# A change to a kernel

A Trainium2 kernel in raw Bass. Each change is traced through the code before it is run; then its result is given, and at the end why.

## The inputs

From the reference program:

~~~python
kernel_name = 'mk_xattn_ffn_d1_seqx_r4_0aba3b'
~~~

The reference program's inputs, by name, type and shape:

~~~text
x: float32 [32, 128, 256]
ctx_1024: float32 [32, 128, 256]
L0_xattn_Wq: float32 [256, 256]
L0_xattn_bq: float32 [256]
L0_xattn_Wk: float32 [256, 256]
L0_xattn_bk: float32 [256]
L0_xattn_Wv: float32 [256, 256]
L0_xattn_bv: float32 [256]
L0_xattn_Wd: float32 [256, 256]
L0_xattn_bd: float32 [256]
L0_ffn_w_red: float32 [256, 16]
L0_ffn_wg: float32 [8, 16]
L0_ffn_W1: float32 [8, 256, 512]
L0_ffn_b1: float32 [8, 512]
L0_ffn_W2: float32 [8, 512, 256]
L0_ffn_b2: float32 [8, 256]
~~~

## The kernel

This version passes the check below. Parts that the changes do not touch are left out, as marked.

~~~python
import concourse.bass as bass
from concourse import mybir
from contextlib import ExitStack
P = 128
C = 256
NH = 16
HD = C // NH
NT = 32
NTOK = NT * P
NE = 8
HID = 512
NG = 16
KC = C // P
KH = HID // P
MIX = 3
NS = NT + NE - 1 - MIX
NSP = NS + 1
NL = NE + 1
EXT = C + NL
NB_ = EXT
RS = EXT + 1
ROW = EXT + 2
RX = ROW
EPS = 1e-5
W1W = KC * HID + KH
NB = P // NH
NC_ = NB // 2
NG_ = NH
W3 = 3 * HD
XR = 14
XC = 4
CR = 5
RB = 6
YR = 4
LAGSB = 4
NH2 = NT // 2
R1 = 20
NH1 = R1 // 2
S1 = (R1 * P - NE * (P - 1)) // P + 1
S2 = NS - S1
S2P = S2 + 1
WHOLE = S2 - MIX
UNITS = WHOLE + 2 * MIX
HALF = P // 2
MIX_AT = NS - 3 - MIX
FAR = 64.0 * P
ROUND = 1.5 * 2.0 ** 23 * P
LAST = NT + 9
FIRST = NT + 2
HOLD = NT - CR
ROUTE = R1 + 7
SLOTS_AT = {t: (t - FIRST,) for t in range(FIRST, LAST + 1)}
NEXT = LAST + 1 - FIRST
MATRIX_AT = (21, 23, 25, 27, 27, 29, 29, 31, 31, 32, 32, 33, 33, 33, 34, 34)
B2_IN = 35
B2_PARTS = 2
STEADY = FIRST + 2
FILLS = {7: 16, 32: 6, 33: 6, 35: 6}
FILLS_ROWS = 8
SECOND_AT = NEXT + 6
INVERSE_IN = (NEXT + 3, NEXT + 4)
ROWS_FIRST = 2
DOUBLE = 3
TAKEN_BY_SCALAR = (6, 7, 8, 9, 10, 11)
SCORES_AT = NEXT + 1
LATE_UP = {NEXT - 1: (1,), NEXT: (3,), NEXT + 1: (5,), NEXT + 2: (7,), NEXT + 3: (9,), NEXT + 4: (11,)}
LATE_TURNED = {NEXT - 1: (2,), NEXT: (4,), NEXT + 1: (6,), NEXT + 2: (8,), NEXT + 3: (10,), NEXT + 5: (13,)}
BLOCKS_STEADY, BLOCKS_ROUTING, BLOCKS_DRAIN = 3, 4, 2
SELR = NH2 + 2
PIECES = (("gsub", R1), ("rv_a", 5), ("rv_a", 10), ("rv_a", 13), ("texp_a", 1), ("selk_a", 1), ("taken_a", 1))
SEMS = ("ld_xx ld_cc ld_x0 ld_x1 ld_x2 ld_c0 ld_c1 st_q0 st_q1 ld_q0 ld_q1 st_r0 st_r1 st_r2 st_r3 st_r4 ld_wq ld_wkv ld_wd ld_wo ld_g ld_gr ld_gt ld_b ld_bd "
        "ld_bc ld_w1 ld_w2 ld_b2 filled ident iotas const cp mask4 pad0 nmax gpow ctr0 ctr gmm gate gx gxs "
        "wqs wTq gsq nr2 wide qq kv kvad qad xb kx pad qk mx lsub exp sm rsm norm tr_a axv axs pvo oT wd x2 nb gm gsub "
        "scaled score st0 va0 va1 ve rs oh cnt rv selr selp selk invmm texp idg ids ig isc yo yb "
        "oh_a cnt_a cnt_r rv_a selr_a selp_a selk_a invmm_a texp_a idg_a taken_a "
        "gat0 gat1 gat2 gat3 gat4 gat5 xg sca0 sca1 sca2 sca3 w1s w1a gT gsum rsc up hid htr second gtr gel down").split()
def live(t):
    return 0 <= t < NT
def slotted(s):
    return 0 <= s < NS
def mixed(s):
    return MIX_AT <= s < MIX_AT + MIX
def column(s):
    return s if s < MIX_AT else s + NS - MIX_AT - MIX if mixed(s) else s - MIX
def units(s):
    return [S1 + WHOLE + 2 * (s - MIX_AT) + h for h in range(2)] if mixed(s) else [column(s)]
def build(nc, x, xc, wkvT, wqT, wdT, Wd, bkvq, bd, bd_col, w_redT, wgT_in, wg, W1b, W2, b2, out):
    f32, bf16, i32 = mybir.dt.float32, mybir.dt.bfloat16, mybir.dt.int32
    ALU, ACT, AX = mybir.AluOpType, mybir.ActivationFunctionType, mybir.AxisListType.X
    qkv_scr = nc.dram_tensor("qkv_scr", [NT // 2, P, NH, 2, W3], f32, kind="Internal").ap()
    row_scr = nc.dram_tensor("row_scr", [NTOK, ROW], f32, kind="Internal").ap()
    es = ExitStack()
    with es:
        def sb(name, shape, dt=f32):
            return es.enter_context(nc.sbuf_tensor(name, shape, dt))
        S = {n: es.enter_context(nc.semaphore(n)) for n in SEMS}
# ... lines 97 to 111 left out
        tri = sb("tri", [P, P], bf16)
        io_e = sb("io_e", [P, NT, NE])
        io_m = sb("io_m", [P, NE, NT])
        io_r = sb("io_r", [P, P, NT // 2], bf16)
        io_k = sb("io_k", [P, NSP, NT // 2], bf16)
# ... lines 117 to 138 left out
        oT = sb("oT", [P, KC, P])
# ... lines 140 to 146 left out
        glog = sb("glog", [P, NT, NE])
        gsc = sb("gsc", [P, CR, NE])
        def bank(name):
            return es.enter_context(nc.psum_tensor(name, [P, 512], f32))
        bT, bQ, bKV, bO, bY, bA, bL, bX = (bank(n) for n in ("bT", "bQ", "bKV", "bO", "bY", "bA", "bL", "bX"))
        lg = bL[:, 0:C].rearrange("p (g j) -> p g j", g=NH)
        pr = bX[:, 0:C]
        def fl(t):
            return t[:, :, :].rearrange("p a b -> p (a b)")
# ... lines 156 to 169 left out
        oh = sb("oh", [P, NT, NE], bf16)
# ... lines 171 to 175 left out
        def early(o, *shape):
            t = r0[:, o:o + (shape[0] if len(shape) == 1 else shape[0] * shape[1])]
            return t if len(shape) == 1 else t.rearrange("p (a b) -> p a b", b=shape[1])
        def late(o, *shape):
            t = x1[:, o:o + (shape[0] if len(shape) == 1 else shape[0] * shape[1])]
            return t if len(shape) == 1 else t.rearrange("p (a b) -> p a b", b=shape[1])
        selr_a = [r0[:, 768 * k:768 * (k + 1)].bitcast(bf16)[:, 0:P * NH1].rearrange("p (r n) -> p r n", r=P)
                  for k in range(2)]
        selk_a = [r0[:, 1536 + 320 * k:1856 + 320 * k].bitcast(bf16)[:, 0:3 * S1 * NH1]
                  .rearrange("p (w k n) -> p w k n", w=3, k=S1) for k in range(2)]
        key_a, top_a, inc_a, gtm_a = early(2176, R1, NE), early(2368, R1), early(2400, NE, R1), early(2592, NE, R1)
        pre_a = early(2176, NE, R1)
        full, finc, fexc, pinc, pexc = (early(2784 + 8 * k, NE) for k in range(5))
        exc_a, slot_a, lim_a = early(2824, NE, R1), early(3016, NE, R1), early(3208, NE, R1)
# ... lines 190 to 198 left out
        both, inc2 = late(2240, 2 * NE), late(2256, 2 * NE)
# ... lines 200 to 222 left out
        def spread(in_):
            return in_.unsqueeze(2).broadcast_to((P, NG_, NC_, HD))
        def quarter(t):
            return t.rearrange("p (g c i) -> p g c i", g=NG_, c=NC_)
        mask_k = mask4[:, :].unsqueeze(1).unsqueeze(3).broadcast_to((P, NG_, NC_, HD))
        def sync_setup(eng):
            eng.dma_start(wT[:, :, 2 * C:3 * C], wqT).then_inc(S["ld_wq"], 16)
            eng.dma_start(wT[:, :, 0:2 * C], wkvT).then_inc(S["ld_wkv"], 16)
            eng.dma_start(bqkv[:, :, :].rearrange("p k c -> p (k c)"), bkvq.broadcast_to((P, 3 * C))
                          ).then_inc(S["ld_b"], 16)
        def sync_setup_output(eng):
            eng.dma_start(wst, Wd.rearrange("(a p) c -> p a c", p=P)).then_inc(S["ld_wo"], 16)
            eng.dma_start(wD[:, :, 0:C], wdT).then_inc(S["ld_wd"], 16)
            eng.dma_start(bdb[:, 0:C], bd.rearrange("(o n) -> o n", o=1).broadcast_to((P, C))).then_inc(S["ld_bd"], 16)
            eng.dma_start(bdm, bd_col).then_inc(S["ld_bc"], 16)
        def expert(eng, m):
            n = m % NE
            if m < NE:
                eng.dma_start(w1b[:, n, :], W1b[n]).then_inc(S["ld_w1"], 16)
            else:
                eng.dma_start(w2[:, n * KH * C:(n + 1) * KH * C], W2[n]).then_inc(S["ld_w2"], 16)
        def sync_x(eng, n):
            if n < NT:
                if n >= XR:
                    eng.wait_ge(S["x2"], n - XR + 2)
                eng.dma_start(xt[:, n % XR:n % XR + 2, 0:C], x[n // 2]).then_inc(S[f"ld_x{n // 2 % 3}"], 16)
        def sync_xc(eng, c):
            if c < NT:
                if c >= XC:
                    eng.wait_ge(S["qq"], c - XC + 2)
                eng.dma_start(xcT[:, c % XC:c % XC + 2, :, :], xc[c // 2]).then_inc(S[f"ld_c{c // 2 % 2}"], 16)
        def sync_inputs(eng):
            eng.wait_ge(S["ld_xx"], 16)
            sync_xc(eng, 2)
            sync_x(eng, 2)
            eng.wait_ge(S["ld_x0"], 16)
            sync_setup_output(eng)
            sync_x(eng, 4)
        def sync_row(eng, g):
            if live(g):
                eng.wait_ge(S["nb"], g + 1)
                eng.wait_ge(S["score"], g + 1)
                eng.dma_start(row_scr[g * P:(g + 1) * P, :], cat[g % CR][:, 0:ROW]).then_inc(S[f"st_r{g % CR}"], 16)
        def sync_matrices(eng, t):
            for m in range(2 * NE):
                if MATRIX_AT[m] == t:
                    expert(eng, m)
# ... lines 270 to 336 left out
        def pool_norm(eng):
            eng.wait_ge(S["filled"], 2)
            eng.wait_ge(S["nmax"], 1)
            eng.tensor_tensor(nri[:, :], nrm[:, :], half8[:, :], ALU.pow).then_inc(S["gpow"], 1)
        def pool_context(eng, a):
            if live(a):
                if a == 0:
                    eng.wait_ge(S["ld_cc"], 16)
                else:
                    eng.wait_ge(S[f"ld_c{a // 2 % 2}"], (a // 4 + 1) * 16)
                if a > 1:
                    eng.wait_ge(S["kv"], a - 1)
                for k in range(KC):
                    i_ = eng.tensor_copy(cp[a % 2][:, k, :].rearrange("p (e c h g) -> p e c h g", e=2, c=NC_, h=2),
                                         xcT[:, a % XC, KC + k, :].rearrange("p (h c e g) -> p e c h g", e=2, c=NC_, h=2))
                i_.then_inc(S["cp"], 1)
# ... lines 353 to 365 left out
        def pool_attention(eng):
            for t in range(-1, LAST + 1):
# ... lines 368 to 374 left out
                if live(n) or live(d):
                    if live(n):
                        eng.wait_ge(S["va0"], n + 1)
                    if live(d):
                        eng.wait_ge(S["va1"], d + 1)
                    eng.tensor_scalar(ve[:, :], va[:, 1:3], EPS, None, ALU.add).then_inc(S["ve"], 1)
                    eng.wait_ge(S["ve"], t + 2)
                    eng.tensor_tensor(cat[d % CR][:, RS:RX + 1], ve[:, :], half2[:, :], ALU.pow).then_inc(S["rs"], 1)
# ... lines 383 to 399 left out
                if live(w):
                    eng.wait_ge(S["gm"], w + 1)
                    eng.tensor_scalar(glog[:, w, :], cat[w % CR][:, C:C + NE], gm[:, :], None,
                                      ALU.add).then_inc(S["gsub"], 1)
                for s in SLOTS_AT.get(t, ()):
                    if s > 0:
                        pool_ffn(eng, s)
        def pool_ffn(eng, s):
# ... lines 408 to 412 left out
            if slotted(c):
                k = c % YR
                if c >= YR:
                    eng.wait_ge(S[f"sca{k}"], c // YR * 16)
                eng.tensor_copy(isc[k][:, :], (idg if c < S1 else ids)[:, column(c):column(c) + 1]).then_inc(S["isc"], 1)
                eng.wait_ge(S["isc"], c + 1)
                eng.wait_ge(S["yo"], c + 1)
# ... lines 420 to 447 left out
        def pool_end(eng):
            for k in range(YR):
                eng.wait_ge(S[f"sca{k}"], len(range(k, NS, YR)) * 16)
        def vector_setup(eng):
# ... lines 452 to 461 left out
            eng.wait_ge(S["nr2"], 1)
            eng.tensor_scalar(nrm[:, :], nr2[:, :], 1e-8, None, ALU.max).then_inc(S["nmax"], 1)
            eng.wait_ge(S["wqs"], 1)
            eng.tensor_tensor(wT[:, :, 2 * C:3 * C], wT[:, :, 2 * C:3 * C],
                              bX[:, 0:C].unsqueeze(1).broadcast_to((P, KC, C)), ALU.add).then_inc(S["wTq"], 1)
            eng.wait_ge(S["ld_gr"], 16)
            eng.tensor_reduce(wsum[:, :], wrT, AX, ALU.add, negate=True).then_inc(S["ctr0"], 1)
            eng.wait_ge(S["ctr0"], 1)
            eng.scalar_tensor_tensor(wrc[0:NG, :, :].rearrange("p a c -> p (a c)"), wsum[:, :].broadcast_to((NG, C)),
# ... lines 471 to 476 left out
            eng.tensor_tensor(gate[:, :, 0:NE], bY[:, C:C + KC * NE].rearrange("p (a e) -> p a e", a=KC),
                              nri[:, :].unsqueeze(1).broadcast_to((P, KC, NE)), ALU.mult).then_inc(S["gate"], 1)
        def shared(s1):
            return s1 + 7 < STEADY
        def blocks(s1):
            if not shared(s1):
                return 0
            return BLOCKS_DRAIN if s1 + 7 >= FIRST else BLOCKS_ROUTING if s1 + 7 >= ROUTE else BLOCKS_STEADY
        def by_vector(s1):
            return sum(1 for s in range(s1 + 1) if blocks(s) < NC_)
        def by_scalar(s1):
            return sum(1 for s in range(s1 + 1) if blocks(s) > 0)
        def expand(eng, s1):
            b = blocks(s1)
            if b < NC_:
                eng.wait_ge(S["tr_a"], s1 + 1)
                if s1 > 0:
                    eng.wait_ge(S["pvo"], s1)
                else:
                    eng.wait_ge(S["mask4"], 1)
                eng.tensor_tensor(quarter(ax[:, :])[:, :, b:, :],
                                  bA[:, 0:C].rearrange("p (g i) -> p g i", g=NG_).unsqueeze(2)
                                  .broadcast_to((P, NG_, NC_ - b, HD)),
                                  mask4[:, b:].unsqueeze(1).unsqueeze(3).broadcast_to((P, NG_, NC_ - b, HD)),
                                  ALU.mult).then_inc(S["axv"], 1)
        def normed(eng, s0):
            eng.wait_ge(S["exp"], s0 + 1)
            eng.tensor_reduce(sm[:, :].rearrange("p (r c) -> p r c", c=NC_),
                              pr.rearrange("p (r j c) -> p r c j", j=NH, c=NC_), AX, ALU.add).then_inc(S["sm"], 1)
            eng.wait_ge(S["sm"], s0 + 1)
            eng.reciprocal(rsm[:, :], sm[:, :]).then_inc(S["rsm"], 1)
            if s0 > 1:
                eng.wait_ge(S["tr_a"], s0 - 1)
            eng.wait_ge(S["rsm"], s0 + 1)
            eng.tensor_tensor(a2[s0 % 2][:, :].rearrange("p (r j c) -> p r j c", j=NH, c=NC_),
                              pr.rearrange("p (r j c) -> p r j c", j=NH, c=NC_),
                              rsm[:, :].rearrange("p (r c) -> p r c", c=NC_).unsqueeze(2)
                              .broadcast_to((P, NC_, NH, NC_)), ALU.mult).then_inc(S["norm"], 1)
        def vector_stats(eng, n):
            if n == 0:
                eng.wait_ge(S["ld_xx"], 16)
            elif n == 1:
                eng.wait_ge(S["ld_x0"], 16)
            else:
                eng.wait_ge(S[f"ld_x{n // 2 % 3}"], (n // 6 + 1) * 16)
            if n > 0:
                eng.wait_ge(S["va0"], n)
            eng.bn_stats(stat[:, :], xt[:, n % XR, 0:C]).then_inc(S["st0"], 1)
            if n > 0:
                eng.wait_ge(S["rs"], n)
            eng.wait_ge(S["st0"], n + 1)
            eng.bn_aggr(va[:, 0:3:2], stat[:, :]).then_inc(S["va0"], 1)
        def vector_kv(eng, a):
            eng.wait_ge(S["kv"], a + 1)
            if a == 0:
                eng.wait_ge(S["ld_b"], 16)
            if a > 3:
                eng.wait_ge(S[f"st_q{a // 2 % 2}"], a // 4 * 16)
            eng.tensor_tensor(record(a)[:, 0:3:2, :, :], bKV[:, :].rearrange("p (w x c) -> p w x c", w=2, c=HD),
                              bqkv[:, 0:2, :].rearrange("p w (x c) -> p w x c", c=HD), ALU.add).then_inc(S["kvad"], 1)
        def vector_q(eng, a):
            eng.wait_ge(S["qq"], a + 1)
            eng.wait_ge(S["rs"], a + 1)
            eng.scalar_tensor_tensor(record(a)[:, 1, :, :], bQ[:, 0:C].rearrange("p (x c) -> p x c", c=HD),
                                     cat[(a - 10) % CR][:, RX:RX + 1],
                                     bqkv[:, 2, :].rearrange("p (x c) -> p x c", c=HD), ALU.mult, ALU.add)
            if a >= XR:
                eng.wait_ge(S["x2"], a - XR + 1)
            eng.tensor_copy(xt[:, a % XR, C:EXT], bQ[:, C:EXT]).then_inc(S["qad"], 1)
        def vector_attention(eng):
            for t in range(LAST + 1):
# ... lines 548 to 558 left out
                    eng.wait_ge(S["ld_bd"], 16)
                    eng.tensor_copy(bdb[:, C:EXT], bY[:, 304:304 + NL])
                    eng.tensor_copy(wD[:, :, C:EXT], bY[:, 320:320 + KC * NL].rearrange("p (a e) -> p a e", a=KC)
                                    ).then_inc(S["gxs"], 1)
                if live(s0):
                    eng.wait_ge(S["qk"], s0 + 1)
                    eng.tensor_reduce(mx[:, :], lg, AX, ALU.max).then_inc(S["mx"], 1)
                    eng.wait_ge(S["mx"], s0 + 1)
                    eng.tensor_tensor(lg, lg, mx[:, :].unsqueeze(2).broadcast_to((P, NH, NH)),
                                      ALU.subtract).then_inc(S["lsub"], 1)
                if live(s1) and t < STEADY:
                    expand(eng, s1)
                if live(s0) and t <= ROUTE:
                    normed(eng, s0)
                if live(w):
                    eng.wait_ge(S["wd"], w + 1)
                    eng.wait_ge(S["xb"], w + 1)
                    if w >= CR:
                        eng.wait_ge(S[f"st_r{w % CR}"], w // CR * 16)
                    eng.tensor_tensor(cat[w % CR][:, 0:EXT], bY[:, 0:EXT], xt[:, w % XR, :],
                                      ALU.add).then_inc(S["x2"], 1)
                    eng.wait_ge(S["x2"], w + 1)
                    if w > 0:
                        eng.wait_ge(S["gsub"], w)
                    eng.tensor_reduce(gm[:, :], cat[w % CR][:, C:C + NE], AX, ALU.max,
                                      negate=True).then_inc(S["gm"], 1)
                if live(s0) and ROUTE < t < STEADY:
                    normed(eng, s0)
                if t == ROUTE + 1:
                    vector_early(eng, 0)
                if live(a) and t >= 7:
                    vector_kv(eng, a)
                    if live(a + 2):
                        vector_stats(eng, a + 2)
                if ROUTE + 1 < t <= ROUTE + 7:
                    vector_early(eng, t - ROUTE)
                if live(a) and t >= 7:
                    vector_q(eng, a)
                if t == ROUTE + 1:
                    vector_early(eng, 1)
                if live(s0) and t >= STEADY:
                    normed(eng, s0)
                if t == NT + 8:
                    vector_late(eng, 0)
                for s in SLOTS_AT.get(t, ()):
                    if t > NT + 8:
                        vector_slot(eng, s)
                        continue
                    vector_weights(eng, s)
                    if live(s1 + 1) and t + 1 >= STEADY:
                        expand(eng, s1 + 1)
                    vector_turned(eng, s)
                    vector_down(eng, s)
        def record(a):
            return qkv[a // 2 % 2][:, :, a % 2, :].rearrange("p x (w c) -> p w x c", c=HD)
        def vector_early(eng, part):
            def after(i_):
                rv_a[0] += 1
                i_.then_inc(S["rv_a"], 1)
                eng.wait_ge(S["rv_a"], rv_a[0])
            if part == 0:
                eng.wait_ge(S["const"], 1)
                eng.wait_ge(S["wide"], 2)
                eng.wait_ge(S["gsub"], R1)
                after(eng.scalar_tensor_tensor(key_a, glog[:, 0:R1, :], 0.0, io_e[:, 0:R1, :], ALU.is_ge, ALU.mult))
                after(eng.tensor_reduce(top_a, key_a, AX, ALU.max))
                eng.tensor_tensor(oh[:, 0:R1, :], key_a, top_a.unsqueeze(2).broadcast_to((P, R1, NE)),
                                  ALU.is_equal).then_inc(S["oh_a"], 1)
            if part == 1:
                eng.wait_ge(S["cnt_a"], 1)
                after(eng.tensor_tensor_scan(inc_a.rearrange("p e n -> p (e n)"),
                                             seg_a[:, :, :].rearrange("p e n -> p (e n)"),
                                             bY[:, EXT:EXT + NE * R1], 0.0, ALU.mult, ALU.add))
                eng.tensor_copy(pre_a, bA[:, C:C + NE * R1].rearrange("p (e n) -> p e n", e=NE)
                                ).then_inc(S["cnt_r"], 1)
                after(eng.scalar_tensor_tensor(gtm_a, inc_a[:, :, R1 - 1:R1].broadcast_to((P, NE, R1)), 1.0 - P,
                                               io_m[:, :, 0:R1], ALU.add, ALU.is_gt))
                after(eng.tensor_reduce(full, gtm_a, AX, ALU.add))
            if part == 2:
                after(eng.tensor_tensor_scan(finc, one8[:, 0:NE], full, 0.0, ALU.mult, ALU.add))
                after(eng.tensor_tensor(fexc, finc, full, ALU.subtract))
                after(eng.tensor_scalar(pinc, finc, float(P), float(S1 * P), ALU.mult, ALU.min))
                after(eng.scalar_tensor_tensor(exc_a, fexc.unsqueeze(2).broadcast_to((P, NE, R1)), float(P), inc_a,
                                               ALU.mult, ALU.add))
                eng.wait_ge(S["cnt_r"], 1)
                after(eng.tensor_tensor(slot_a, pre_a, exc_a, ALU.add))
            if part == 3:
                after(eng.tensor_tensor(lim_a, pinc.unsqueeze(2).broadcast_to((P, NE, R1)), slot_a, ALU.is_le))
                after(eng.scalar_tensor_tensor(slot_a, lim_a, FAR, slot_a, ALU.mult, ALU.add))
                after(eng.tensor_tensor(slot_a, slot_a, ohe_a, ALU.mult))
            if part == 4:
                after(eng.tensor_reduce(pos_a, slot_a.rearrange("p e n -> p n e"), AX, ALU.add))
                after(eng.tensor_scalar(rnd_a, pos_a, (1.0 - P) / 2, ROUND, ALU.add, ALU.add))
                after(eng.tensor_scalar(posk_a, rnd_a, ROUND, None, ALU.subtract))
                after(eng.tensor_tensor(posr_a, pos_a, posk_a, ALU.subtract))
                after(eng.tensor_tensor(tcmp_a, pinc.unsqueeze(1).broadcast_to((P, S1, NE)),
                                        io_k[:, 0:S1, 0:1].broadcast_to((P, S1, NE)), ALU.is_le))
                after(eng.tensor_reduce(tsum_a, tcmp_a, AX, ALU.add))
                eng.tensor_scalar(texp[:, 0:S1], tsum_a, float(NE - 1), None, ALU.min).then_inc(S["texp_a"], 1)
            if part in (5, 6):
                k = part - 5
                n = slice(k * NH1, (k + 1) * NH1)
                eng.tensor_tensor(selr_a[k], io_r[:, :, 0:NH1], posr_a[:, n].unsqueeze(1)
                                  .broadcast_to((P, P, NH1)), ALU.is_equal).then_inc(S["selr_a"], 1)
                after(eng.tensor_tensor(selk_a[k][:, 0, :, :], io_k[:, 0:S1, 0:NH1],
                                        posk_a[:, n].unsqueeze(1).broadcast_to((P, S1, NH1)), ALU.is_equal))
                eng.tensor_scalar(selk_a[k][:, 1, :, :], selk_a[k][:, 0, :, :], pid[:, :], None,
                                  ALU.mult).then_inc(S["selp_a"], 1)
                eng.tensor_tensor(selk_a[k][:, 2, :, :], selk_a[k][:, 0, :, :],
                                  io_n[:, n].unsqueeze(1).broadcast_to((P, S1, NH1)),
                                  ALU.mult).then_inc(S["selk_a"], 1)
            if part == 6:
                after(eng.tensor_scalar(pexc, fexc, float(P), float(S1 * P), ALU.mult, ALU.min))
                eng.tensor_tensor(taken[:, :], pinc, pexc, ALU.subtract).then_inc(S["taken_a"], 1)
            if part == 7:
                eng.wait_ge(S["invmm_a"], 1)
                after(eng.tensor_scalar(inv2_a, bKV[:, 0:S1], -float(P), None, ALU.add))
                eng.scalar_tensor_tensor(idg[:, 0:S1], bKV[:, S1:2 * S1], float(P), inv2_a, ALU.mult,
                                         ALU.add).then_inc(S["idg_a"], 1)
        def vector_late(eng, part):
            def after(i_):
                rv[0] += 1
                i_.then_inc(S["rv"], 1)
                eng.wait_ge(S["rv"], rv[0])
            if part == 0:
                eng.wait_ge(S["gsub"], NT)
                eng.wait_ge(S["pvo"], NT)
                eng.wait_ge(S["taken_a"], 1)
                after(eng.scalar_tensor_tensor(key, glog[:, R1:NT, :], 0.0, io_e[:, R1:NT, :], ALU.is_ge, ALU.mult))
                after(eng.tensor_reduce(top, key, AX, ALU.max))
                eng.tensor_scalar(far, pos_a, float(S1 * P), FAR, ALU.is_lt, ALU.mult)
                eng.tensor_tensor(oh[:, R1:NT, :], key, top.unsqueeze(2).broadcast_to((P, NT - R1, NE)),
                                  ALU.is_equal).then_inc(S["oh"], 1)
            if part == 1:
                eng.wait_ge(S["cnt"], 1)
                after(eng.tensor_tensor_scan(inc.rearrange("p e n -> p (e n)"),
                                             seg[:, :, :].rearrange("p e n -> p (e n)"),
                                             bA[:, 0:NT * NE], 0.0, ALU.mult, ALU.add))
                after(eng.tensor_tensor(rest, inc[:, :, NT - 1], taken[:, :], ALU.subtract))
                after(eng.scalar_tensor_tensor(gtm, rest.unsqueeze(2).broadcast_to((P, NE, NT)), -float(HALF),
                                               io_m[:, :, :], ALU.add, ALU.is_gt))
            if part == 2:
                after(eng.tensor_reduce(til, gtm, AX, ALU.add))
                after(eng.scalar_tensor_tensor(odd, til, float(P), rest, ALU.mult, ALU.is_lt))
                after(eng.tensor_tensor_scan(inc2, one8[:, :], both, 0.0, ALU.mult, ALU.add))
            if part == 3:
                after(eng.tensor_tensor(texc, tinc, til, ALU.subtract))
                eng.tensor_scalar(over, oinc, -2.0 * MIX, 0.0, ALU.add, ALU.max)
                after(eng.scalar_tensor_tensor(shift, texc, float(P), taken[:, :], ALU.mult, ALU.subtract))
                eng.tensor_tensor(rank, over, oinc, ALU.add)
                after(eng.tensor_tensor(exc, shift.unsqueeze(2).broadcast_to((P, NE, NT)), inc, ALU.add))
                eng.scalar_tensor_tensor(rank, tinc, 2.0, rank, ALU.mult, ALU.add)
                after(eng.tensor_tensor(slot, bY[:, 0:NT * NE].rearrange("p (e n) -> p e n", e=NE), exc, ALU.add))
            if part == 4:
                after(eng.scalar_tensor_tensor(lim, tinc.unsqueeze(2).broadcast_to((P, NE, NT)), float(P), slot,
                                               ALU.mult, ALU.is_le))
                after(eng.tensor_scalar(delta, rank, -float(HALF), float(S2 * P), ALU.mult, ALU.add))
            if part == 5:
                after(eng.tensor_tensor(lim, lim, delta.unsqueeze(2).broadcast_to((P, NE, NT)), ALU.mult))
                after(eng.tensor_tensor(slot, slot, lim, ALU.add))
            if part == 6:
                after(eng.tensor_tensor(slot, slot, ohe, ALU.mult))
            if part == 7:
                after(eng.tensor_reduce(pos, slot.rearrange("p e n -> p n e"), AX, ALU.add))
                after(eng.tensor_tensor(pos[:, 0:R1], pos[:, 0:R1], far, ALU.add))
                after(eng.tensor_scalar(rnd, pos, (1.0 - P) / 2, ROUND, ALU.add, ALU.add))
                after(eng.tensor_scalar(posk, rnd, ROUND, None, ALU.subtract))
                after(eng.tensor_tensor(posr, pos, posk, ALU.subtract))
            if part in (8, 10):
                k = (part - 8) // 2
                n = slice(k * NH2, (k + 1) * NH2)
                after(eng.tensor_tensor(selk[k][:, 0, :, :], io_k[:, 0:S2P, :],
# ... lines 731 to 736 left out
            if part in (9, 11):
                k = (part - 9) // 2
                n = slice(k * NH2, (k + 1) * NH2)
                eng.tensor_tensor(selr[k], io_r[:, :, :], posr[:, n].unsqueeze(1).broadcast_to((P, P, NH2)),
                                  ALU.is_equal).then_inc(S["selr"], 1)
            if part == 12:
                eng.wait_ge(S["invmm"], 1)
                after(eng.tensor_scalar(inv2, bO[:, 0:S2], -float(P), None, ALU.add))
                after(eng.scalar_tensor_tensor(inv, bO[:, S2P:S2P + S2], float(P), inv2, ALU.mult, ALU.add))
                eng.tensor_scalar(idg[:, S1:NS], inv, 0.0, None, ALU.max).then_inc(S["idg"], 1)
                after(eng.tensor_scalar(emp, bO[:, S2P:S2P + S2], 0.0, float(NTOK + P), ALU.is_equal, ALU.mult))
                eng.tensor_tensor(ids[:, S1:NS], emp, inv, ALU.add).then_inc(S["ids"], 1)
            if part == 13:
                eng.scalar_tensor_tensor(unit, tinc, float(P), delta, ALU.mult, ALU.add)
# ... lines 751 to 758 left out
                after(eng.tensor_reduce(tsum, tcmp, AX, ALU.add))
                eng.tensor_scalar(texp[:, S1:S1 + UNITS], tsum, float(NE - 1), None, ALU.min).then_inc(S["texp"], 1)
        def vector_slot(eng, s):
            vector_weights(eng, s)
            for part in LATE_UP.get(s, ()):
                vector_late(eng, part)
            vector_turned(eng, s)
            vector_hidden(eng, s)
            for part in LATE_TURNED.get(s, ()):
                vector_late(eng, part)
            vector_down(eng, s)
            if s == INVERSE_IN[1]:
                vector_late(eng, 12)
        def vector_weights(eng, s):
            n = s - 1
            if n == 0:
                eng.wait_ge(S["texp_a"], 1)
                eng.wait_ge(S["ld_w1"], 16 * NE)
            if n == S1:
# ... lines 778 to 787 left out
        def vector_turned(eng, s):
            n = s - 1
            if slotted(n):
                eng.wait_ge(S["gtr"], n + 1)
                if n > 1:
                    eng.wait_ge(S["up"], n - 1)
                eng.tensor_copy(gT[n % 2][:, :, :], bT[:, 0:C].rearrange("p (a c) -> p a c", a=KC)).then_inc(S["gT"], 1)
        def vector_hidden(eng, s):
            a = s - 2
            if mixed(a):
                eng.wait_ge(S["up"], a + 1)
                eng.wait_ge(S["gel"], a - 1)
                eng.tensor_copy(w1s[a % 2][:, 0:HID], bH[a % 2][:, :]).then_inc(S["hid"], 1)
        def vector_down(eng, s):
            b = s - 3
            if b == 0:
                eng.wait_ge(S["ld_b2"], 16 * B2_PARTS)
            if slotted(b):
                k = b % YR
                eng.tensor_reduce(gsum[b % 2], gr[b % RB][:, C:C + NE], AX, ALU.add).then_inc(S["gsum"], 1)
                eng.wait_ge(S["gsum"], b + 1)
                eng.reciprocal(rsc[b % 2], gsum[b % 2]).then_inc(S["rsc"], 1)
                eng.wait_ge(S["down"], b + 1)
                for h, eb in enumerate(held_v[b]):
                    n = slice(HALF * h, HALF * (h + 1)) if mixed(b) else slice(0, P)
                    i_ = eng.tensor_tensor(yb[b % 2][n, :], bQ[n, 0:C], b2b[n, bass.ds(eb * C, C)], ALU.add)
                i_.then_inc(S["yb"], 1)
                eng.wait_ge(S["yb"], b + 1)
                if b >= YR:
                    eng.wait_ge(S[f"sca{k}"], b // YR * 16)
                eng.wait_ge(S["rsc"], b + 1)
                eng.scalar_tensor_tensor(yo[k], yb[b % 2], rsc[b % 2], gr[b % RB][:, 0:C],
                                         ALU.mult, ALU.add).then_inc(S["yo"], 1)
        def moments(eng, w):
            eng.wait_ge(S["rs"], w + 10)
            eng.activation(junk[:, :], cat[w % CR][:, 0:C], ACT.Square, bias=cat[w % CR][:, EXT - 1:EXT],
                           scale=C ** -0.5, accum_out=va[:, 1:2]).then_inc(S["va1"], 1)
# ... lines 825 to 877 left out
        def scalar_scores(eng):
            eng.wait_ge(S["scaled"], CR)
            for d in range(HOLD, NT):
                eng.activation(cat[d % CR][:, C:C + NE], gsc[:, d - HOLD, :], ACT.Exp).then_inc(S["score"], 1)
                eng.wait_ge(S["score"], d + 1)
        def scalar_pad(eng, z):
            eng.wait_ge(S[f"ld_q{z // 2 % 2}"], (z // 4 + 1) * 32)
            if z > 2:
                eng.wait_ge(S["pvo"], z - 2)
            if z == 0:
                eng.wait_ge(S["pad0"], 1)
            for h in range(2):
                n = slice(64 * h, 64 * (h + 1))
                i_ = eng.activation(pad[n, z % 3, :].rearrange("p (k g h d) -> p k g h d", k=2, g=NG_, h=2)
                                    [:, :, :, h, :], ql[z // 2 % 2][n, :, z % 2, HD:W3]
                                    .rearrange("p g (k d) -> p k g d", k=2), ACT.Copy)
            i_.then_inc(S["pad"], 1)
        def scalar_row(eng, t, d):
            eng.wait_ge(S["rs"], t + 2)
            r = cat[d % CR][:, RS:RS + 1]
            eng.wait_ge(S["gsub"], d + 1)
            if d < HOLD:
                eng.activation(cat[d % CR][:, C:C + NE], glog[:, d, :], ACT.Exp, scale=r).then_inc(S["score"], 1)
            else:
                eng.activation(gsc[:, d - HOLD, :], glog[:, d, :], ACT.Copy, scale=r).then_inc(S["scaled"], 1)
        def scalar_expand(eng, s1):
            eng.wait_ge(S["tr_a"], s1 + 1)
            if blocks(s1) < NC_:
                eng.wait_ge(S["axv"], by_vector(s1))
            if s1 > 0:
                eng.wait_ge(S["pvo"], s1)
            else:
                eng.wait_ge(S["mask4"], 1)
            for b in range(blocks(s1)):
                i_ = eng.activation(quarter(ax[:, :])[:, :, b, :], bA[:, 0:C].rearrange("p (g i) -> p g i", g=NG_),
                                    ACT.Copy, scale=mask4[:, b:b + 1])
            i_.then_inc(S["axs"], 1)
        def scalar_rows(eng, s):
            n = s - 1
            if slotted(n):
                k = n % RB
                eng.wait_ge(S[f"gat{k}"], (n // RB + 1) * 16)
                if n > 1:
                    eng.wait_ge(S["gtr"], n - 1)
                eng.activation(xg[n % 2], gr[k][:, 0:C], ACT.Identity, bias=gr[k][:, NB_:NB_ + 1],
                               scale=gr[k][:, RS:RS + 1]).then_inc(S["xg"], 1)
# ... lines 924 to 939 left out
        def scalar_weights(eng, s):
            n = s - 1
            if n in TAKEN_BY_SCALAR:
                ex = eng.value_load(texp[0:1, n:n + 1], min_val=0, max_val=NE - 1)
                eng.wait_ge(S["gel"], n - 1)
                eng.activation(w1s[n % 2], w1f[:, bass.ds(ex * W1W, W1W)], ACT.Copy).then_inc(S["w1a"], 1)
# ... lines 946 to 965 left out
        def fill(eng, n, bank_=bX):
            for _ in range(n):
                eng.transpose(bank_[:, 0:P], ident[:, :], ident[:, :])
        def tensor_setup(eng):
            eng.wait_ge(S["ident"], 1)
            fill(eng, 16)
            tensor_means(eng)
            fill(eng, 4, bA)
        def tensor_means(eng):
            eng.wait_ge(S["ld_wq"], 16)
            for k in range(KC):
                i_ = eng.matmul(bX[:, 0:C], mean, wT[:, k, 2 * C:3 * C], start=(k == 0), stop=(k == KC - 1))
            i_.then_inc(S["wqs"], 1)
        def tensor_weights(eng):
            eng.wait_ge(S["ctr"], 1)
            eng.wait_ge(S["ld_gt"], 16)
            for k in range(KC):
                i_ = eng.matmul(bY[:, C + k * NE:C + (k + 1) * NE], wrc[0:NG, k, :], wgT[:, :], start=True, stop=True)
            i_.then_inc(S["gmm"], 1)
# ... lines 985 to 998 left out
        def logits(eng, out_, stat, moving):
            for q in range(2):
                for m in range(KC):
                    for r in range(4):
                        g = 8 * q + 4 * m + r
                        i_ = eng.matmul(out_[32 * r:32 * (r + 1), m * P:(m + 1) * P]
                                        .rearrange("p (c q j) -> p c q j", c=NC_, q=2)[:, :, q, :],
                                        stat[:, 32 * g:32 * (g + 1)], moving[:, g * 64:(g + 1) * 64],
                                        start=True, stop=True)
            return i_
        def values(eng, out_, stat, moving):
            for q in range(2):
                for m in range(KC):
                    for r in range(4):
                        g = 8 * q + 4 * m + r
                        i_ = eng.matmul(out_[32 * r:32 * (r + 1), m * P + q * 64:m * P + (q + 1) * 64],
                                        stat[:, 32 * g:32 * (g + 1)],
                                        moving[:, (8 * m + 2 * r + q) * 64:(8 * m + 2 * r + q + 1) * 64],
                                        start=True, stop=True)
            return i_
        def tensor_attention(eng):
            for t in range(LAST + 1):
# ... lines 1021 to 1023 left out
                if live(s0):
# ... lines 1025 to 1028 left out
                    logits(eng, bL, pad[:, s0 % 3, 0:2 * C], kx[:, s0 % 2, :]).then_inc(S["qk"], 1)
                if t == ROUTE + 2:
                    eng.wait_ge(S["cnt_r"], 1)
                if live(s1) and t < STEADY:
                    tensor_turn(eng, t, s1)
                if t == FIRST + 2:
                    fill(eng, FILLS_ROWS, bT)
                    tensor_rows(eng, 1)
                if live(w):
                    if w > 0:
                        eng.wait_ge(S["x2"], w)
                    else:
                        eng.wait_ge(S["gxs"], 1)
                        eng.wait_ge(S["ld_wd"], 16)
                    eng.wait_ge(S["oT"], w + 1)
                    for k in range(KC):
                        i_ = eng.matmul(bY[:, 0:EXT], oT[:, k, :], wD[:, k, :], start=(k == 0), stop=(k == KC - 1))
                    i_.then_inc(S["wd"], 1)
                if live(a) and t >= 8:
                    tensor_project(eng, a)
                if t == ROUTE + 7:
                    tensor_inverse_a(eng)
                fill(eng, FILLS.get(t, 0), bT)
                if live(s1):
                    eng.wait_ge(S["axv"], by_vector(s1))
                    eng.wait_ge(S["axs"], by_scalar(s1))
                if t == ROUTE + 1:
                    eng.wait_ge(S["x2"], w + 1)
                    tensor_counts_a(eng)
# ... lines 1058 to 1074 left out
                if t < 7:
                    fill(eng, 3, bA)
        def tensor_project(eng, a):
            tensor_kv(eng, a)
# ... lines 1079 to 1090 left out
        def tensor_turn(eng, t, s1):
            eng.wait_ge(S["norm"], s1 + 1)
            if s1 > 0:
                eng.wait_ge(S["axv"], by_vector(s1 - 1))
                eng.wait_ge(S["axs"], by_scalar(s1 - 1))
            for k in range(KC):
                i_ = eng.transpose(bA[:, k * P:(k + 1) * P], a2[s1 % 2][:, k * P:(k + 1) * P], ident[:, :])
            i_.then_inc(S["tr_a"], 1)
        def tensor_gate(eng):
            eng.wait_ge(S["ld_bc"], 16)
            eng.wait_ge(S["ld_wo"], 16)
            for k in range(KC):
                eng.matmul(bY[:, 304:304 + NL], bdm[:, k, :], gate[:, k, :], start=(k == 0), stop=(k == KC - 1))
            for c in range(KC):
                for k in range(KC):
                    i_ = eng.matmul(bY[:, 320 + c * NL:320 + (c + 1) * NL], wst[:, k, c * P:(c + 1) * P], gate[:, k, :],
                                    start=(k == 0), stop=(k == KC - 1))
            i_.then_inc(S["gx"], 1)
        def tensor_counts_a(eng):
            eng.wait_ge(S["oh_a"], 1)
            eng.wait_ge(S["const"], 1)
            eng.matmul(bA[:, C:C + NE * R1], tri[:, :], ohe_a, start=True, stop=True)
            eng.matmul(bY[:, EXT:EXT + NE * R1], ones[:, :], ohe_a, start=True, stop=True).then_inc(S["cnt_a"], 1)
        def tensor_inverse_a(eng):
            eng.wait_ge(S["kvad"], NT)
            for n in range(R1):
                k = n // NH1
                if n % NH1 == 0:
                    eng.wait_ge(S["selk_a"], k + 1)
                i_ = eng.matmul(bKV[:, 0:2 * S1], selr_a[k][:, :, n % NH1],
                                selk_a[k][:, 1:3, :, n % NH1].rearrange("p w k -> p (w k)"),
                                start=(n == 0), stop=(n == R1 - 1))
            i_.then_inc(S["invmm_a"], 1)
        def tensor_counts(eng):
            eng.wait_ge(S["oh"], 1)
            eng.wait_ge(S["x2"], NT)
            eng.wait_ge(S["axv"], by_vector(NT - 1))
            eng.wait_ge(S["axs"], by_scalar(NT - 1))
            eng.matmul(bY[:, 0:NT * NE], tri[:, :], ohe, start=True, stop=True)
            eng.matmul(bA[:, 0:NT * NE], ones[:, :], ohe, start=True, stop=True).then_inc(S["cnt"], 1)
        def tensor_inverse(eng, lo, hi):
            if lo == 0:
# ... lines 1133 to 1143 left out
        def tensor_up(eng, s):
            a = s - 2
            if slotted(a):
# ... lines 1147 to 1153 left out
                if mixed(a):
# ... lines 1155 to 1163 left out
                    i_.then_inc(S["up"], 1)
                    return
                if a in TAKEN_BY_SCALAR:
                    eng.wait_ge(S["w1a"], sum(1 for n in TAKEN_BY_SCALAR if n <= a))
# ... lines 1168 to 1175 left out
        def tensor_rows(eng, s):
            n = s - 1
            if slotted(n):
                eng.wait_ge(S["xg"], n + 1)
                if n > 0:
                    eng.wait_ge(S["gT"], n)
                for k in range(KC):
                    i_ = eng.transpose(bT[:, k * P:(k + 1) * P], xg[n % 2][:, k * P:(k + 1) * P], ident[:, :])
                i_.then_inc(S["gtr"], 1)
        def tensor_hidden(eng, s):
            a = s - 2
            if mixed(a):
                eng.wait_ge(S["hid"], a - MIX_AT + 1)
                eng.wait_ge(S["gel"], a)
                for k in range(KH):
                    i_ = eng.transpose(bA[:, k * P:(k + 1) * P], w1s[a % 2][:, k * P:(k + 1) * P], ident[:, :])
                i_.then_inc(S["htr"], 1)
        def tensor_down(eng, s):
            b = s - 3
            if b == 0:
                eng.wait_ge(S["texp_a"], 1)
                eng.wait_ge(S["ld_w2"], 16 * NE)
            if b == S1:
# ... lines 1199 to 1222 left out
        rv_a, rv, held_v, held_t = [0], [0], {}, {}
        engines = es.enter_context(nc.Block(no_gpsimd_drain=True))
        @engines.sync
        def _(eng):
            sync_setup(eng)
            sync_attention(eng)
        @engines.gpsimd
        def _(eng):
            pool_setup(eng)
            pool_attention(eng)
            for s in range(NEXT, NS + LAGSB):
                pool_ffn(eng, s)
            pool_end(eng)
        @engines.vector
        def _(eng):
            vector_setup(eng)
            vector_attention(eng)
            for s in range(NEXT, NS + LAGSB):
                vector_slot(eng, s)
# ... lines 1242 to 1270 left out
    def blocks(w, n):
        return w.reshape(n, P, -1).transpose(1, 0, 2)
    i = {k.replace("L0_xattn_", "").replace("L0_ffn_", ""): np.asarray(v) for k, v in inputs.items()}
    x, ctx = i["x"], i["ctx_1024"]
    def by_channel(w):
        return w.reshape(-1, NH, HD).transpose(0, 2, 1).reshape(-1, C)
# ... lines 1277 to 1296 left out
def kernel(**inputs):
# ... lines 1298 to 1302 left out
    for name, laid in laid_out(inputs, np).items():
        a = np.ascontiguousarray(laid)
        arrays[f"in_{name}"] = a
        args.append(nc.dram_tensor(f"in_{name}", a.shape, mybir.dt.from_np(a.dtype), kind="ExternalInput").ap())
    out = nc.dram_tensor("out", [NTOK, C], mybir.dt.float32, kind="ExternalOutput").ap()
# ... lines 1308 to 1311 left out
~~~

## The check

Each version is built for the chip and then run in the instruction-level simulator with its race detector on. The run must end, and the outputs must be finite and agree with the reference within bounds. A version can fail by a data race, a semaphore race, a deadlock, NaN or inf, wrong values, a read of memory that it has not written, or a refusal by the build. The simulator fills memory that was never written with NaN and refuses most reads of bytes that still belong to an earlier tile.

## Change 1, to the kernel above

~~~diff
--- before.py
+++ after.py
@@ -67,7 +67,11 @@
 LATE_TURNED = {NEXT - 1: (2,), NEXT: (4,), NEXT + 1: (6,), NEXT + 2: (8,), NEXT + 3: (10,), NEXT + 5: (13,)}
 BLOCKS_STEADY, BLOCKS_ROUTING, BLOCKS_DRAIN = 3, 4, 2
 SELR = NH2 + 2
-PIECES = (("gsub", R1), ("rv_a", 5), ("rv_a", 10), ("rv_a", 13), ("texp_a", 1), ("selk_a", 1), ("taken_a", 1))
+GROUP = 4
+GROUPS = R1 // GROUP
+GROUP_AT = {min(GROUP * g + 13, ROUTE + 1): g for g in range(GROUPS)}
+RV_COUNTS = 2 * GROUPS + 3
+PIECES = (("gsub", R1), ("rv_a", RV_COUNTS), ("rv_a", RV_COUNTS + 5), ("rv_a", RV_COUNTS + 8))
 SEMS = ("ld_xx ld_cc ld_x0 ld_x1 ld_x2 ld_c0 ld_c1 st_q0 st_q1 ld_q0 ld_q1 st_r0 st_r1 st_r2 st_r3 st_r4 ld_wq ld_wkv ld_wd ld_wo ld_g ld_gr ld_gt ld_b ld_bd "
         "ld_bc ld_w1 ld_w2 ld_b2 filled ident iotas const cp mask4 pad0 nmax gpow ctr0 ctr gmm gate gx gxs "
         "wqs wTq gsq nr2 wide qq kv kvad qad xb kx pad qk mx lsub exp sm rsm norm tr_a axv axs pvo oT wd x2 nb gm gsub "
@@ -568,6 +572,8 @@
                                       ALU.subtract).then_inc(S["lsub"], 1)
                 if live(s1) and t < STEADY:
                     expand(eng, s1)
+                if t == ROUTE + 7:
+                    vector_early(eng, 7)
                 if live(s0) and t <= ROUTE:
                     normed(eng, s0)
                 if live(w):
@@ -584,14 +590,16 @@
                                       negate=True).then_inc(S["gm"], 1)
                 if live(s0) and ROUTE < t < STEADY:
                     normed(eng, s0)
-                if t == ROUTE + 1:
-                    vector_early(eng, 0)
+                if t in GROUP_AT:
+                    vector_choice(eng, GROUP_AT[t])
                 if live(a) and t >= 7:
                     vector_kv(eng, a)
                     if live(a + 2):
                         vector_stats(eng, a + 2)
-                if ROUTE + 1 < t <= ROUTE + 7:
+                if ROUTE + 1 < t < ROUTE + 7:
                     vector_early(eng, t - ROUTE)
+                if t == ROUTE + 7:
+                    vector_early(eng, 8)
                 if live(a) and t >= 7:
                     vector_q(eng, a)
                 if t == ROUTE + 1:
@@ -611,35 +619,39 @@
                     vector_down(eng, s)
         def record(a):
             return qkv[a // 2 % 2][:, :, a % 2, :].rearrange("p x (w c) -> p w x c", c=HD)
-        def vector_early(eng, part):
+        def routed(eng):
             def after(i_):
                 rv_a[0] += 1
                 i_.then_inc(S["rv_a"], 1)
                 eng.wait_ge(S["rv_a"], rv_a[0])
-            if part == 0:
+            return after
+        def vector_choice(eng, g):
+            after = routed(eng)
+            n = slice(GROUP * g, GROUP * (g + 1))
+            if g == 0:
                 eng.wait_ge(S["const"], 1)
                 eng.wait_ge(S["wide"], 2)
-                eng.wait_ge(S["gsub"], R1)
-                after(eng.scalar_tensor_tensor(key_a, glog[:, 0:R1, :], 0.0, io_e[:, 0:R1, :], ALU.is_ge, ALU.mult))
-                after(eng.tensor_reduce(top_a, key_a, AX, ALU.max))
-                eng.tensor_tensor(oh[:, 0:R1, :], key_a, top_a.unsqueeze(2).broadcast_to((P, R1, NE)),
-                                  ALU.is_equal).then_inc(S["oh_a"], 1)
+            eng.wait_ge(S["gsub"], GROUP * (g + 1))
+            after(eng.scalar_tensor_tensor(key_a[:, n, :], glog[:, n, :], 0.0, io_e[:, n, :], ALU.is_ge, ALU.mult))
+            after(eng.tensor_reduce(top_a[:, n], key_a[:, n, :], AX, ALU.max))
+            eng.tensor_tensor(oh[:, n, :], key_a[:, n, :], top_a[:, n].unsqueeze(2).broadcast_to((P, GROUP, NE)),
+                              ALU.is_equal).then_inc(S["oh_a"], 1)
+        def vector_early(eng, part):
+            after = routed(eng)
             if part == 1:
                 eng.wait_ge(S["cnt_a"], 1)
+                eng.tensor_copy(pre_a, bA[:, C:C + NE * R1].rearrange("p (e n) -> p e n", e=NE)
+                                ).then_inc(S["cnt_r"], 1)
                 after(eng.tensor_tensor_scan(inc_a.rearrange("p e n -> p (e n)"),
                                              seg_a[:, :, :].rearrange("p e n -> p (e n)"),
                                              bY[:, EXT:EXT + NE * R1], 0.0, ALU.mult, ALU.add))
-                eng.tensor_copy(pre_a, bA[:, C:C + NE * R1].rearrange("p (e n) -> p e n", e=NE)
-                                ).then_inc(S["cnt_r"], 1)
-                after(eng.scalar_tensor_tensor(gtm_a, inc_a[:, :, R1 - 1:R1].broadcast_to((P, NE, R1)), 1.0 - P,
-                                               io_m[:, :, 0:R1], ALU.add, ALU.is_gt))
-                after(eng.tensor_reduce(full, gtm_a, AX, ALU.add))
+                after(eng.tensor_scalar(fexc, inc_a[:, :, R1 - 1], (1.0 - P) / 2, ROUND, ALU.add, ALU.add))
+                after(eng.tensor_scalar(full, fexc, ROUND, None, ALU.subtract))
             if part == 2:
                 after(eng.tensor_tensor_scan(finc, one8[:, 0:NE], full, 0.0, ALU.mult, ALU.add))
                 after(eng.tensor_tensor(fexc, finc, full, ALU.subtract))
-                after(eng.tensor_scalar(pinc, finc, float(P), float(S1 * P), ALU.mult, ALU.min))
-                after(eng.scalar_tensor_tensor(exc_a, fexc.unsqueeze(2).broadcast_to((P, NE, R1)), float(P), inc_a,
-                                               ALU.mult, ALU.add))
+                after(eng.tensor_scalar(pinc, finc, float(S1 * P), None, ALU.min))
+                after(eng.tensor_tensor(exc_a, fexc.unsqueeze(2).broadcast_to((P, NE, R1)), inc_a, ALU.add))
                 eng.wait_ge(S["cnt_r"], 1)
                 after(eng.tensor_tensor(slot_a, pre_a, exc_a, ALU.add))
             if part == 3:
@@ -651,6 +663,7 @@
                 after(eng.tensor_scalar(rnd_a, pos_a, (1.0 - P) / 2, ROUND, ALU.add, ALU.add))
                 after(eng.tensor_scalar(posk_a, rnd_a, ROUND, None, ALU.subtract))
                 after(eng.tensor_tensor(posr_a, pos_a, posk_a, ALU.subtract))
+            if part == 8:
                 after(eng.tensor_tensor(tcmp_a, pinc.unsqueeze(1).broadcast_to((P, S1, NE)),
                                         io_k[:, 0:S1, 0:1].broadcast_to((P, S1, NE)), ALU.is_le))
                 after(eng.tensor_reduce(tsum_a, tcmp_a, AX, ALU.add))
@@ -667,8 +680,7 @@
                 eng.tensor_tensor(selk_a[k][:, 2, :, :], selk_a[k][:, 0, :, :],
                                   io_n[:, n].unsqueeze(1).broadcast_to((P, S1, NH1)),
                                   ALU.mult).then_inc(S["selk_a"], 1)
-            if part == 6:
-                after(eng.tensor_scalar(pexc, fexc, float(P), float(S1 * P), ALU.mult, ALU.min))
+                after(eng.tensor_scalar(pexc, fexc, float(S1 * P), None, ALU.min))
                 eng.tensor_tensor(taken[:, :], pinc, pexc, ALU.subtract).then_inc(S["taken_a"], 1)
             if part == 7:
                 eng.wait_ge(S["invmm_a"], 1)
@@ -1107,7 +1119,7 @@
                                     start=(k == 0), stop=(k == KC - 1))
             i_.then_inc(S["gx"], 1)
         def tensor_counts_a(eng):
-            eng.wait_ge(S["oh_a"], 1)
+            eng.wait_ge(S["oh_a"], GROUPS)
             eng.wait_ge(S["const"], 1)
             eng.matmul(bA[:, C:C + NE * R1], tri[:, :], ohe_a, start=True, stop=True)
             eng.matmul(bY[:, EXT:EXT + NE * R1], ones[:, :], ohe_a, start=True, stop=True).then_inc(S["cnt_a"], 1)
~~~

### Trace

**1. The diff, hunk by hunk.**
- Constants: `GROUP = 4`, `GROUPS = 5`, `GROUP_AT`, `RV_COUNTS = 13`; `PIECES` goes from seven entries to four.
- `vector_attention`: part 7 moves before `normed` at t = 34, `vector_choice` runs at the `GROUP_AT` steps, and part 8 runs at t = 34.
- Part 0 becomes `vector_choice(g)`, on slices of `key_a`, `top_a`, `oh`; semaphores `gsub`, `rv_a`, `oh_a`.
- Part 1: the `pre_a` copy (bA, `cnt_r`) now precedes the scan (bY); `full` comes from rounding.
- Part 2: `pinc`, `exc_a` lose their factor P.
- Part 4 splits; the `texp` half becomes part 8.
- `if part == 6:` disappears, so `pexc` and `taken` sit under `part in (5, 6)`.
- `tensor_counts_a` waits `oh_a` for 5.

**2. Group steps.** `min(4g+13, 28)` gives {13:0, 17:1, 21:2, 25:3, 28:4}. With `ROUTE = 27`, part 1 still comes at t = 28, after group 4. The slices are 0:4, 4:8, 8:12, 12:16 and 16:20, which cover R1 = 20. Group g waits `gsub` for 4(g+1): 4, 8, 12, 16, 20. Each `gsub` follows a `gm` that Vector issued earlier. At t = 28 the old code already waited for 20, and the early groups ask for proportionally older rows. No cycle shows here.

**3. `rv_a` counts.** Two per group make 10; part 1 adds 3 (scan, `fexc`, `full`), so 13 = `RV_COUNTS`. Part 2 adds 5 (18) and part 3 adds 3 (21), matching +5 and +8. Old values were 5, 10 and 13 by the same count. The use of `PIECES` is left out, so its indexing and the engine that waits cannot be settled.

**4. Are the rounded values equal to the old ones?** ROUND = 1.5·2^30, where an fp32 step is 128. For x = 128k + r, x − 63.5 lies within 63.5 of 128k, so the result is 128k. `full` is already in rows; `finc` and `fexc` scale with it. Then `pinc = min(finc, 1664)` with S1 = 1544//128 + 1 = 13, and `exc_a = fexc + inc_a`. These equal the old products. `fexc` as scratch is rewritten in part 2 after `full` has consumed it, both through `after`. Values agree.

**5. `key_a` and `pre_a` share r0 at 2176.** Does the early copy destroy keys still needed? Part 1 waits `cnt_a`, which follows Tensor's `eng.wait_ge(S["oh_a"], GROUPS)`, so all five groups' reads of `key_a` are complete. `inc_a` at 2400 to 2560 does not touch `pre_a` at 2176 to 2336. The definition of r0 is left out, so its use before t = 13 cannot be followed.

**6. `taken` under parts 5 and 6.** It is now computed twice from unchanged `pinc` and `fexc`, so both results are identical; `taken_a` ends at 2. The only printed wait asks for 1, on Vector itself, and later `rv` waits separate the second write from the read in late part 1. `pexc` at 2816 to 2824 stops just before `exc_a` at 2824. This is redundant rather than wrong.

**7. Part 7 before `normed` at t = 34: does it deadlock?** It waits `invmm_a`. Tensor reaches `tensor_inverse_a` after logits, `tensor_turn` and the `wd` matmul. These need a `norm`, `x2` and `selk_a` that were produced by t = 33; `kvad` reached 32 at t = 31. Vector's own `expand` and `lsub` of t = 34 precede part 7. Printed lines show no cycle.

**8. Part 8.** `texp` is written at t = 34, before `vector_weights` waits `texp_a` at s = 1 (t = 35). `tensor_down` also waits `texp_a`. `pinc` and `tcmp_a` are now used after `idg_a`; whether a gather buffer overlays them is in left-out lines.

**9. What did `cnt_r` cover, and what does it cover now?** Before, `after(...tensor_tensor_scan(... bY[:, EXT:EXT + NE * R1] ...))` completed before the copy of bA that carried `then_inc(S["cnt_r"], 1)`. One increment thus released bA and bY. Now the copy raises `cnt_r` first, and the scan reads bY columns 265 to 425 afterwards.

Tensor at t = 29 runs `eng.wait_ge(S["cnt_r"], 1)`, then `tensor_turn` into bA, which the copy does cover. Next comes `eng.matmul(bY[:, 0:EXT], oT[:, k, :], wD[:, k, :], ...)`. Columns 0 to 265 and 265 to 425 are disjoint, but one bank holds all 512 fp32 columns. The Trainium skill's PSUM page says a TensorE write and a VectorE read on one bank and quadrant collide even at disjoint columns, and that order must be guarded by bank.

**10. Do other waits of that matmul close it?** `eng.wait_ge(S["x2"], w)` asks for the add of the preceding row, issued at t = 28 before `vector_choice` and part 1, so it can pass before the scan. `eng.wait_ge(S["oT"], w + 1)` rests on the preceding `pvo`, whose `axv` comes from an expand also ahead of part 1. `norm` for `tensor_turn` comes from `normed` at t = 28, again ahead of part 1.

An order could come only from a left-out place, for example ScalarE writing `oT` after an `exp` that needs the t = 29 `lsub`, or a `PIECES` wait on `rv_a` 13 placed on Tensor before the matmul. Neither is printed.

**11. Is bank order otherwise kept here?** `tensor_counts_a` is preceded by `eng.wait_ge(S["x2"], w + 1)`, although its bY columns lie outside the `x2` read. That guard is by bank. The reverse direction, scan before the next `wd`, has lost its printed guard.

**12. Forecast.** Counts, rounding, the repeated `taken` and the new group waits close on printed lines. The fault met first is at t = 29: the scan of bY and the next `wd` matmul into the same bank have no printed order once `cnt_r` is raised by the earlier copy. It is possible rather than certain, since left-out waits in ScalarE or Tensor code may order them. A PSUM data race is the likeliest failure.

Verdict before the run: it fails with a data race (chance of passing: 42 in 100).

### Result

The version failed with a data race.

~~~text
PsumBankConflict: PSUM bank conflict (core 0): PE WRITE(bY) and the earlier DVE READ(bY) both use PSUM bank 4, partitions 0-31, and nothing orders them: the earlier instruction is DVE instruction #356 and engine PE is only synchronized with DVE instructions through #355.
Prior Instruction I-2473 : DVE TensorScalarPtr out=[dt.float32@r0_set+2400:[[3800, 128], [1, 160]]] in=[dt.float32@seg_a_set:[[160, 128], [1, 160]], 0, dt.float32@bY_set+265:[[512, 128], [1, 160]]] op0=AluOpType.mult reverse0=False op1=AluOpType.add reverse1=False apply_transpose=False is_tensor_scalar_addr=False is_scalar_tensor_tensor=True is_tensor_tensor_scan=True negate_second_output=False  update:S[rv_a]++1
Current Instruction I-6818 :  PE Matmult wait:S[oT]>=22 out=[dt.float32@bY_set:[[512, 128], [1, 265]]] in=[dt.float32@wD_set:[[530, 128], [1, 265]], dt.float32@oT_set:[[256, 128], [1, 128]]] start_tensor_calc=True stop_tensor_calc=False tile_size=(128, 128) tile_position=(0, 0) 
~~~

## Trying a fix

Steps 9 and 10 found it: DVE #356 is the scan of bY+265 that updates `rv_a`, PE is synchronized through #355, the `pre_a` copy raising `cnt_r`, and the matmul waits only `oT` >= 22 (w = 21). Tensor needs the scan's own count, 2 * GROUPS + 1 = 11, keeping the early copy.

~~~diff
--- before.py
+++ after.py
@@ -1054,4 +1054,6 @@
                         eng.wait_ge(S["ld_wd"], 16)
                     eng.wait_ge(S["oT"], w + 1)
+                    if t == ROUTE + 2:
+                        eng.wait_ge(S["rv_a"], 2 * GROUPS + 1)
                     for k in range(KC):
                         i_ = eng.matmul(bY[:, 0:EXT], oT[:, k, :], wD[:, k, :], start=(k == 0), stop=(k == KC - 1))
~~~

The five groups raise `rv_a` to 10 and the scan to 11, so the matmul at t = 29 follows the bank's last read in part 1. Later increments follow those counted, so no semaphore race arises. The scan needs only `cnt_a` from Tensor at t = 28, which leaves no cycle. The remaining risk is a second fault behind this one: buffers overlaid on r0 once part 8 runs after `idg_a`, or the doubled `taken`. Chance of passing: 82 in 100.

The patched version passed the check.

The run confirms that a wait for `rv_a` at 11 before the t = 29 matmul closes the conflict, and that neither part 8 nor the doubled `taken`, both named as risks, fails the check; the patched version was not run on a chip. Before the scan Vector also waits for `kv` and `qq` in `vector_kv` and `vector_q`; their increments are in left-out lines, so that the new wait makes no cycle rests on the run. The patch cures the fault. It gives up any overlap of that matmul with the scan and keeps the early copy. Issuing the scan before the copy again is another place to mend, untested.

## Why change 1 failed

The rule comes from the Trainium skill's PSUM page: two engines on one bank and quadrant must be ordered, whatever the columns. Before the change, the scan went through `after` ahead of the `pre_a` copy, so the single `cnt_r` increment that Tensor awaits at t = 29 covered both reads.

On a chip (not run) an overlap would raise `PSUM_COLLISION`, and by that page the colliding read mostly returns wrong data; nothing printed forbids the overlap.

The trace in hindsight. Step 9 decided it, by seeing that `cnt_r` no longer covers the scan. Step 10 then tested `x2`, `oT` and `norm` and found no printed order. Both hold.

Recounted: 10 + 3 = 13, then 18 and 21; S1 = 13; fp32 step 128; bY columns 265 to 425 with the end exclusive.

Step 10 left open a ScalarE chain through `oT` or a `PIECES` wait on Tensor. The first result settles both: neither orders Tensor behind the scan. Step 7's "`kvad` reached 32 at t = 31" rests on the left-out definition of `a`. The use of `PIECES` (step 3) and any overlay (step 8) stayed in left-out lines. The repeated `taken` (step 6) also stands in the patched version, which passed.

To carry over. When a change reorders two PSUM reads that shared one release semaphore, check which read now carries the increment, and whether the other engine's next write to each bank, even at disjoint columns, still waits for the last read of that bank.
